# Four-direction selective scan, then attention with relative positions, over images

A Trainium2 kernel in raw Bass, and a series of changes to it. Each change is traced through the code, then its result is given.

Each engine loops over four images; an image passes through group norm, a gated convolution, a selective scan, an output projection, and attention with 12 heads. The scan has 96 items, six tiles of 16 states. For each item the tensor engine broadcasts a B row into `banks(0)` and a C row into one of two bank pairs; the scalar engine copies B to `BSB` and writes the decay to `DA`; `DBU` is formed, on the GPSIMD engine for all items but the first; and the vector engine scans into `HS` and multiplies by C into `HC`. The tensor engine sums `HC` in `banks(6)`, and the scalar engine saves that sum to `YSB` after every 32 items. Counting semaphores such as `scan_done`, `hc_ready` and `acc_done` order each write against the reads of the same slot or bank.

## The inputs

The reference program's inputs, by name, type and shape:

~~~text
x: float32 [4, 32, 32, 384]
L0_conv_in_proj_w: float32 [384, 384]
L0_conv_conv_w: float32 [192, 1, 3, 3]
L0_conv_conv_b: float32 [192]
L0_conv_x_proj_w: float32 [4, 56, 192]
L0_conv_dt_projs_w: float32 [4, 192, 24]
L0_conv_dt_projs_b: float32 [4, 192]
L0_conv_A_logs: float32 [768, 16]
L0_conv_Ds: float32 [768]
L0_conv_out_norm_g: float32 [192]
L0_conv_out_norm_b: float32 [192]
L0_conv_out_proj_w: float32 [384, 192]
L1_conv_w_qkv: float32 [384, 1152]
L1_conv_b_qkv: float32 [1152]
L1_conv_w_proj: float32 [384, 384]
L1_conv_b_proj: float32 [384]
L1_conv_rel_pos_h: float32 [95, 32]
L1_conv_rel_pos_w: float32 [95, 32]
~~~

## The kernel

This version passes the check below. Parts that the changes do not touch are left out, as marked.

~~~python
from contextlib import ExitStack
import concourse.bass as bass
from concourse import mybir
P = 128
B, IMG, C = 4, 32, 384
L = IMG * IMG
CT = C // P
HALF = L // 2
DI, NST, RANK, DIRS = 192, 16, 24, 4
SEQ = DIRS * DI // P
XT = 64
ITEMS = SEQ * NST
NH, HD = 12, 32
HG = P // HD
GROUPS = NH // HG
QB = L // P
STEPS = QB * HG
REL = 2 * IMG - 1
ATT_SCALE = float(HD) ** -0.5
GN_EPS = 1e-5
LN_EPS = 1e-5
SMALL = 2.0 ** -7
DT_AT, EXP_AT, LN_AT, SERIES_AT, SERIES_END_AT, THIRD_AT, PICK_AT, DELTA_AT, DU_AT = 6, 7, 9, 7, 8, 11, 9, 11, 13
C_LAG, ACC_LAG = 3, 5
A_LOG_MAX = 80.0
TILE_ORDER = [0, 3, 1, 4, 2, 5]
F32 = mybir.dt.float32
BF16 = mybir.dt.bfloat16
U8 = mybir.dt.uint8
ALU = mybir.AluOpType
ACT = mybir.ActivationFunctionType
AX_X = mybir.AxisListType.X
KEPT = {
    "group_mean": (3 * P, C), "ident": (P, P), "to_low": (P, P), "to_high": (P, P), "turn": (P, P),
    "chan_mean": (P, P), "head_rows": (NH, C), "rel_h": (P, REL * HG), "rel_w": (P, REL * HG),
}
SCAN_MATS = {"w_in": (3 * P, C), "w_xdbl": (3 * P, 2 * P), "w_dt": (P, SEQ * P)}
ATT_MATS = {"w_qkv": (3 * P, 3 * C), "cos": (P, L), "sin": (P, L)}
TAIL_MATS = {"w_out": (2 * P, C), "w_proj": (3 * P, C)}
COLS = {
    "conv_w": 2 * 9, "conv_b": 2, "dt_b": SEQ, "a_log": SEQ * NST, "skip": 2 * DIRS,
    "norm_g": 2, "norm_b": 2, "b_qkv": 9, "b_proj": 3,
}
class Signal:
    def __init__(self, sem, per_image, unit=1):
        self.sem, self.per_image, self.unit = sem, per_image, unit
    def after(self, b, n):
        return n * self.unit
def build(nc, x, mats, cols, sel_in, onehot, out):
    ctx = ExitStack()
    with ctx:
        def sb(name, shape, dt=F32):
            return ctx.enter_context(nc.sbuf_tensor(name, shape, dt))
        def signal(name, per_image, unit=1):
            return Signal(ctx.enter_context(nc.semaphore(name)), per_image, unit)
        X = sb("residual", [P, CT, L])
        XN = sb("normed", [P, CT, L])
        W = {}
        for name, (rows, width) in (KEPT | TAIL_MATS).items():
            W[name] = sb(name, [min(rows, P), max(rows // P, 1), width])
        COL = {name: sb(name, [P, width]) for name, width in COLS.items()}
        one = sb("one", [P, 1])
        eps = sb("eps", [P, 1])
        a_neg = sb("a_neg", [P, SEQ * NST])
        a_low = sb("a_low", [P, SEQ * NST])
        a_inf = sb("a_inf", [P, SEQ * NST])
        skip_sum = sb("skip_sum", [P, 2])
        bk_scaled = sb("bk_scaled", [P, GROUPS])
        bn = sb("bn", [P, CT, 2, 6])
        mv = sb("mv", [P, CT, 2])
        gs = sb("gs", [P, CT, 2])
        g_tmp = sb("g_tmp", [P, CT])
        g_rstd = sb("g_rstd", [P, CT])
        neg_max = sb("neg_max", [P, 4])
        row_sum = sb("row_sum", [P, QB, NH])
        M0 = -(-max(sum(max(rows // P, 1) * width for rows, width in ATT_MATS.values()),
                    sum(max(rows // P, 1) * width for rows, width in SCAN_MATS.values()) + 3 * NST * P // 2) // HALF)
        arena = sb("arena", [P, M0 * HALF + 34 * L])
        PS = ctx.enter_context(nc.psum_tensor("PS", [P, 8 * HALF], F32))
        def banks(k, n=2):
            return PS[:, k * HALF:(k + n) * HALF]
        PADDED = PS[:, 2 * HALF:2 * HALF + (IMG // 2 + 2) * IMG]
        def place_mats(which, at):
            for name, (rows, width) in which.items():
                k = max(rows // P, 1)
                W[name] = arena[:, at:at + k * width].rearrange("p (k c) -> p k c", k=k)
                at += k * width
            return at
        at = place_mats(SCAN_MATS, 0)
        SEL = arena[0:3 * 2 * NST, at:at + 3 * NST * P // 2].bitcast(BF16).rearrange("p (s c) -> p s c", c=P)
        place_mats(ATT_MATS, 0)
        def from_mats(k, n=1):
            o = M0 * HALF + k * L
            return arena[:, o:o + n * L].rearrange("p (n l) -> p n l", n=n)
        U, YSB, ZS, DTS = from_mats(0, 3), from_mats(3, 3), from_mats(6, 2), from_mats(8)[:, 0, :]
        BCS = from_mats(9, 2).rearrange("p n l -> p (n l)").bitcast(BF16).rearrange("p (g l) -> p g l", g=4)
        DELTA, DU = from_mats(11, 2), from_mats(13, 2)
        SE, SQ3, SR = [from_mats(15 + k)[:, 0, :] for k in range(3)]
        MASK = from_mats(18)[:, 0, 0:L // 4].bitcast(U8)
        R3, R_HC = 3, 4
        HS, DA, BSB, DBU, HC = (from_mats(19, 2), from_mats(21, 3), from_mats(24, R3), from_mats(27, R3),
                                from_mats(30, R_HC))
        CONV = from_mats(19, 2)
        BCP = from_mats(21, 2).rearrange("p n l -> p (n l)").bitcast(BF16)[:, 0:3 * L].rearrange(
            "p (a l) -> p a l", a=3)
        REST = from_mats(23, 2)
        YF, SQ, RSTD = from_mats(11, 2), from_mats(13, 2), from_mats(15)[:, 0, :]
        QX, KX = from_mats(19, HG), from_mats(23, HG)
        V = from_mats(0, 3).rearrange("p n l -> p (n l)").rearrange("p (t c) -> p t c", t=QB)
        OT = from_mats(3, 3)
        PR = from_mats(6, 2)
        QKC = from_mats(8, 3)
        RELC = from_mats(30, 4).rearrange("p (g a) l -> p g a l", g=2)
        PT = from_mats(11, 8).rearrange("p n l -> p (n l)").rearrange("p (s j t q) -> p s j t q", s=2, j=HG, t=QB)
        RAW = [from_mats(k)[:, 0, h * HALF:(h + 1) * HALF] for k in (27, 17) for h in range(2)]
        RT1, RT2 = [from_mats(28 + k)[:, 0, :].rearrange("p (s l) -> p s l", s=2) for k in range(2)]
        OUT = from_mats(27, 3)
        RT = from_mats(10)[:, 0, :]
# ... lines 119 to 121 left out
        a_exp = ctx.enter_context(nc.semaphore("a_exp"))
        image_done = ctx.enter_context(nc.semaphore("image_done"))
        clearing = ctx.enter_context(nc.semaphore("clearing"))
        image_open = ctx.enter_context(nc.semaphore("image_open"))
# ... lines 126 to 130 left out
        out_stored = ctx.enter_context(nc.semaphore("out_stored"))
        conv_input_done = ctx.enter_context(nc.semaphore("conv_input_done"))
# ... lines 133 to 208 left out
        def steps(eng, sig, b):
            count = [0]
            def link(ins):
                count[0] += 1
                ins.then_inc(sig.sem, 1)
                eng.wait_ge(sig.sem, sig.after(b, count[0]))
            return link
        per_image = range(x_loaded.sem.num, act_step.sem.num + 1)
        def leave_image(eng, b):
            eng.sem_inc(image_done, 1)
            eng.wait_ge(image_open, b + 1)
        PREPARED = [(0, "q"), (0, "k"), (1, "q"), (2, "q"), (1, "k"), (2, "k")]
        PLACE = {(0, "q"): 0, (0, "k"): 1, (1, "q"): 0, (2, "q"): 2, (1, "k"): 1, (2, "k"): 1}
        JOBS = [[(kind, n) for kind in ("proj", "turn", "rel") for n in range(4)],
# ... lines 223 to 226 left out
        START = [(m, ()) for m in range(5)] + [(5, (0,)), (6, ()), (7, (1,)), (8, (2,)), (9, (3,)), (10, (4,)),
                                               (11, (5,)), (None, (6, 7))]
        JOB_AT = [{2 + m * 7 // 5: m for m in range(len(JOBS[1]))}, {6 + 4 * m: m for m in range(len(JOBS[2]))}, {}]
        ROPE_FOR, REL_FOR = [4, 10, 12], [4, 12, 12]
        def job_bank(phase, m):
            return 7 if phase else 4 + m % 4
        def last_use(n):
            return n - 4 if n < 6 else n - 2
        LATE = [("sums", 0), ("norm", 0, 0), ("norm", 1, 0), ("sums", 1), ("norm", 0, 1), ("norm", 1, 1),
                ("next",), None, None, ("sums", 2), ("norm", 2, 0), ("proj", 0, 0), ("proj", 1, 0), ("proj", 2, 0)]
        LATE_AT = {2 * m + 2: job for m, job in enumerate(LATE) if job}
        def norm_count(g, h):
            return 2 * h + g + 1 if g < 2 else 5 + h
        N_COLUMNS = len(COLS) + 1
        LATER = [name for name in KEPT if name != "group_mean"]
        N_CONST = len(LATER) + len(TAIL_MATS)
        block = ctx.enter_context(nc.Block())
        @block.sync
        def _(sp):
            def load_mats(which, sig):
                for name in which:
                    rows = which[name][0]
                    at = W[name][:, :, :] if name in KEPT or name in TAIL_MATS else W[name]
                    sp.dma_start(at, mats[name].rearrange("(k p) c -> p k c", k=max(rows // P, 1))
                                 ).then_inc(sig.sem, 16)
            def load_scan(i, sig):
                sp.dma_start(XN[:, :, :], x[bass.ds(i, 1), :, :].rearrange("o (k p) l -> p (o k) l", p=P)
                             ).then_inc(sig.sem, 16)
                load_mats(SCAN_MATS, sig)
                sp.dma_start(SEL, sel_in).then_inc(sig.sem, 16)
# ... lines 257 to 265 left out
            with sp.Fori(0, B) as b:
# ... lines 267 to 269 left out
                for part, ready in enumerate((bc_hi, bc_mid, bc_split)):
                    sp.wait_ge(ready.sem, ready.after(b, 1))
                    for g in range(4):
                        sp.dma_start(BCS[32 * part:32 * part + 32, g, :], BCP[32 * g:32 * g + 32, part, :]
                                     ).then_inc(bcs_loaded.sem, 16)
                sp.wait_ge(acc_done.sem, acc_done.after(b, ITEMS))
                load_mats(ATT_MATS, att_loaded)
                for j in range(HG):
                    sp.dma_start(KX[HD:3 * HD, j, :], onehot).then_inc(onehot_loaded.sem, 16)
                def operands(g, j):
                    rows = slice(HD * j, HD * j + HD)
                    return [(QX[0:HD, j, :], QKC[rows, PLACE[g, "q"], :]),
                            (KX[0:HD, j, :], QKC[rows, PLACE[g, "k"], :]),
                            (QX[HD:2 * HD, j, :], RELC[j::HG, g // 2, 0, :]),
                            (QX[2 * HD:3 * HD, j, :], RELC[j::HG, g // 2, 1, :])]
# ... lines 285 to 308 left out
        def _(pe):
            pe.wait_ge(columns.sem, 16 * N_COLUMNS)
            def half_product(dst, h, pairs):
                for k, (lhs, rhs) in enumerate(pairs):
                    last = pe.matmul(dst, lhs, rhs(h), start=(k == 0), stop=(k == len(pairs) - 1))
                return last
            def product(dst, pairs):
                for h in range(2):
                    for k, (lhs, rhs) in enumerate(pairs):
                        last = pe.matmul(dst[:, h * HALF:(h + 1) * HALF], lhs, rhs(h),
                                         start=(k == 0), stop=(k == len(pairs) - 1))
                return last
            def flat(ap):
                return lambda h: ap[:, h * HALF:(h + 1) * HALF]
            def turned(ap):
                return lambda h: ap.rearrange("p (w h) -> p h w", h=IMG)[:, h * (IMG // 2):(h + 1) * (IMG // 2), :]
            def group_stats(ready, done, n, bank):
                pe.wait_ge(ready.sem, n)
                for m in range(CT):
                    near = [k for k in range(CT) if abs(k - m) <= 1]
                    for k in near:
                        last = pe.matmul(PS[:, bank * HALF + 2 * m:bank * HALF + 2 * m + 2],
                                         W["group_mean"][:, k, m * P:(m + 1) * P], mv[:, k, :],
                                         start=(k == near[0]), stop=(k == near[-1]), skip_group_check=True)
                last.then_inc(done.sem, 1)
            group_stats(first_gn[0], first_gn[1], 1, 7)
            pe.wait_ge(xn_first.sem, 1)
            pe.wait_ge(first_mats.sem, first_mats.after(0, len(SCAN_MATS) + 1))
            xn = [flat(XN[:, k, :]) for k in range(CT)]
            def conv_input():
                product(banks(4), [(W["w_in"][:, k, 0:P], xn[k]) for k in range(CT)]).then_inc(conv_input_done, 1)
            conv_input()
            with pe.Fori(0, B) as b:
                pe.wait_ge(pads_zero.sem, pads_zero.after(b, 1))
                for part, row, first_row, n_rows in ((0, 1, 0, 15), (0, 16, 15, 2), (1, 0, 15, 16), (1, 16, 31, 1)):
                    for k in range(CT):
                        last = pe.matmul(PADDED[XT * part:XT * part + XT, row * IMG:(row + n_rows) * IMG],
                                         W["w_in"][:, k, P:DI], XN[:, k, first_row * IMG:(first_row + n_rows) * IMG],
                                         start=(k == 0), stop=(k == CT - 1), skip_group_check=True)
                last.then_inc(xh_psum.sem, 1)
                for c0, rows, bank in ((DI, P, 0), (DI + P, XT, 6)):
                    last = product(banks(bank)[0:rows, :],
                                   [(W["w_in"][:, k, c0:c0 + rows], xn[k]) for k in range(CT)])
                last.then_inc(z_psum.sem, 1)
                def x_proj(which, k):
                    for h in range(2):
                        last = pe.matmul(banks(4 + 2 * which + h, 1), W["w_xdbl"][:, k, which * P:(which + 1) * P],
                                         U[:, k, h * HALF:(h + 1) * HALF], start=(k == 0), stop=(k == 2),
                                         skip_group_check=True)
                    return last
                slot = [0]
                def b_slot():
                    if slot[0]:
                        pe.wait_ge(bslot_free.sem, bslot_free.after(b, slot[0]))
                    slot[0] += 1
                def dt_product(s):
                    b_slot()
                    t = TILE_ORDER[s]
                    product(banks(0), [(W["w_dt"][:, 0, t * P:(t + 1) * P], flat(DTS))]
                            ).then_inc(bslot_full.sem, 1)
                def broadcast(dst, i, c):
                    s, n = divmod(i, NST)
                    t = TILE_ORDER[s]
                    return product(dst, [(SEL[:, (t % 3) * NST + n, :], flat(BCS[0:96, 2 * (t // 3) + c, :]))])
                def c_product(i):
                    if i >= 2:
                        pe.wait_ge(hc_ready.sem, hc_ready.after(b, i - 1))
                    broadcast(banks(2 + 2 * (i % 2)), i, 1).then_inc(cslot_full.sem, 1)
                def accumulate(i):
                    pe.wait_ge(hc_ready.sem, hc_ready.after(b, i + 1))
                    pair, k = divmod(i, 2 * NST)
                    if k == 0 and pair:
                        pe.wait_ge(y_saved.sem, y_saved.after(b, pair))
                    for h in range(2):
                        last = pe.matmul(banks(6)[:, h * HALF:(h + 1) * HALF], W["ident"][:, 0, :],
                                         HC[:, i % R_HC, h * HALF:(h + 1) * HALF],
                                         start=(k == 0), stop=(k == 2 * NST - 1), skip_group_check=True)
                    last.then_inc(acc_done.sem, 1)
                pe.wait_ge(z_read.sem, z_read.after(b, 1))
                pe.wait_ge(u_ready.sem, u_ready.after(b, 1))
# ... lines 389 to 398 left out
                pe.wait_ge(bcs_loaded.sem, bcs_loaded.after(b, 12))
                for i in range(ITEMS):
                    s, n = divmod(i, NST)
                    b_slot()
                    broadcast(banks(0), i, 0).then_inc(bslot_full.sem, 1)
                    if n == DT_AT and s < SEQ - 1:
                        dt_product(s + 1)
                    if i >= C_LAG:
                        c_product(i - C_LAG)
                    if i >= ACC_LAG:
                        accumulate(i - ACC_LAG)
                def bank(k, h):
                    return banks(2 * k + h, 1)
                low, high, idn = W["to_low"][:, 0, :], W["to_high"][:, 0, :], W["ident"][:, 0, :]
                def add_sums(dst, h, lhs, rhs, start=False, stop=False):
                    return pe.matmul(dst, lhs, rhs(h), start=start, stop=stop, skip_group_check=True)
                for i in range(ITEMS, ITEMS + ACC_LAG):
                    if i - C_LAG < ITEMS:
                        c_product(i - C_LAG)
                    accumulate(i - ACC_LAG)
                    if i == ITEMS:
                        pe.wait_ge(bslot_free.sem, bslot_free.after(b, ITEMS + SEQ))
                        for h in range(2):
                            add_sums(bank(0, h), h, idn, flat(YSB[:, 0, :]), start=True)
                    elif i == ITEMS + 1:
                        for h in range(2):
                            add_sums(bank(0, h), h, low, turned(YSB[:, 1, :]))
                    elif i == ITEMS + 2:
                        pe.wait_ge(hc_ready.sem, hc_ready.after(b, ITEMS - 1))
                        for h in range(2):
                            add_sums(bank(1, h)[0:XT, :], h, idn[:, 0:XT], flat(YSB[:, 1, :]), start=True)
                pe.wait_ge(y_saved.sem, y_saved.after(b, 3))
                for h in range(2):
                    add_sums(bank(0, h), h, high, turned(YSB[:, 2, :]), stop=True)
                    add_sums(bank(1, h)[0:XT, :], h, low[:, 0:XT], turned(YSB[:, 2, :]), stop=True
                             ).then_inc(y_psum.sem, 1)
                cm = W["chan_mean"][:, 0, :]
                for h in range(2):
                    pe.wait_ge(yf_ready.sem, yf_ready.after(b, h + 1))
                    half_product(bank(2, h), h, [(cm, flat(YF[:, 0, :])), (cm[0:XT, :], flat(YF[0:XT, 1, :]))]
                                 ).then_inc(mean_psum.sem, 1)
                for h in range(2):
                    pe.wait_ge(sq_ready.sem, sq_ready.after(b, h + 1))
                    half_product(bank(3, h), h, [(cm, flat(SQ[:, 0, :])), (cm[0:XT, :], flat(SQ[0:XT, 1, :]))]
                                 ).then_inc(var_psum.sem, 1)
                for h in range(2):
                    pe.wait_ge(yg_ready.sem, yg_ready.after(b, h + 1))
                    for m in range(CT):
                        last = half_product(bank(m, h), h, [
                            (W["w_out"][:, 0, m * P:(m + 1) * P], flat(YF[:, 0, :])),
                            (W["w_out"][0:XT, 1, m * P:(m + 1) * P], flat(YF[0:XT, 1, :]))])
                        last.then_inc(op_psum.sem, 1)
                group_stats(gn_stats, gn_psum, 1, 6)
                pe.wait_ge(xn_ready.sem, xn_ready.after(b, 1))
                pe.wait_ge(att_loaded.sem, att_loaded.after(b, len(ATT_MATS)))
                def value_product(t, k):
                    if t >= 4 and k == 0:
                        pe.wait_ge(v_saved.sem, v_saved.after(b, t - 3))
                    last = pe.matmul(banks(t % 4, 1)[:, 0:C], XN[:, k, t * P:(t + 1) * P],
                                     W["w_qkv"][:, k, 2 * C:3 * C], start=(k == 0), stop=(k == CT - 1))
                    if k == CT - 1:
                        last.then_inc(v_psum.sem, 1)
# ... lines 461 to 498 left out
                def scores(s):
                    g, k = divmod(s, STEPS)
                    qb, j = divmod(k, HG)
                    if qb == 0:
                        pe.wait_ge(head_loaded[j].sem, head_loaded[j].after(b, 4 * (g + 1)))
                    if s >= 2:
                        pe.wait_ge(exp_done.sem, exp_done.after(b, s - 1))
                    product(banks(2 * (s % 2)), [(QX[0:3 * HD, j, qb * P:(qb + 1) * P], flat(KX[0:3 * HD, j, :]))]
                            ).then_inc(s_psum.sem, 1)
                def turn_probs(s):
                    pe.wait_ge(exp_done.sem, exp_done.after(b, s + 1))
                    if s:
                        pe.wait_ge(pt_saved.sem, pt_saved.after(b, s))
                    for t in range(QB):
                        last = pe.transpose(banks(4)[:, t * P:(t + 1) * P], PR[:, s % 2, t * P:(t + 1) * P], idn)
                    last.then_inc(pt_psum.sem, 1)
                def weigh(n):
                    g = n // QB
                    pe.wait_ge(pt_saved.sem, pt_saved.after(b, HG * (n + 1)))
                    if n:
                        pe.wait_ge(o_saved.sem, o_saved.after(b, n))
                    for t in range(QB):
                        for j in range(HG):
                            head = HG * g + j
                            last = pe.matmul(banks(6, 1)[HD * j:HD * j + HD, (n % 2) * P:(n % 2 + 1) * P],
                                             V[:, t, head * HD:(head + 1) * HD], PT[:, n % 2, j, t, :],
                                             start=(t == 0), stop=(t == QB - 1), skip_group_check=True)
                    last.then_inc(o_psum.sem, 1)
                def late(job):
# ... lines 528 to 543 left out
                    elif job[0] == "norm":
# ... lines 545 to 549 left out
                        pe.matmul(banks(7, 1), W["head_rows"][0:rows, 0, at:at + P],
                                  RT[0:rows, h * HALF:(h + 1) * HALF],
                                  start=True, stop=True).then_inc(rb_psum.sem, 1)
                    elif job[0] == "next":
                        pe.wait_ge(on_ready.sem, on_ready.after(b, 4))
# ... lines 555 to 562 left out
                def project(m, ks):
                    for k in ks:
                        last = pe.matmul(banks(m, 1), W["w_proj"][:, k, m * P:(m + 1) * P], OT[:, k, HALF:L],
                                         start=(k == 0), stop=(k == CT - 1), skip_group_check=True)
                    return last
# ... lines 568 to 602 left out
        def _(dve):
# ... lines 604 to 609 left out
            dve.tensor_reduce(skip_sum[:, :], sk, AX_X, ALU.add).then_inc(prep.sem, 1)
            dve.tensor_scalar(bk_scaled[:, :], COL["b_qkv"][:, 3:6], ATT_SCALE, None, ALU.mult).then_inc(prep.sem, 1)
            dve.wait_ge(prep.sem, 4)
            dve.wait_ge(first_x.sem, first_x.after(0, 1))
            def half_stats(src, h):
                for k in range(CT):
                    last = dve.bn_stats(bn[:, k, h, :], src[:, k, h * HALF:(h + 1) * HALF])
                return last
            def group_moments(link, stats):
                for k in range(CT):
                    last = dve.bn_aggr(mv[:, k, :], bn[:, k, :, :])
                link(last)
                link(dve.tensor_tensor(g_tmp[:, :], mv[:, :, 0], mv[:, :, 0], ALU.mult))
                dve.tensor_tensor(mv[:, :, 1], mv[:, :, 1], g_tmp[:, :], ALU.add).then_inc(stats.sem, 1)
            def group_variance(link, psum, var, n, bank):
                dve.wait_ge(psum.sem, n)
                link(dve.tensor_copy(gs[:, :, :], PS[:, bank * HALF:bank * HALF + 2 * CT].rearrange(
                    "p (m t) -> p m t", t=2)))
                link(dve.tensor_tensor(g_tmp[:, :], gs[:, :, 0], gs[:, :, 0], ALU.mult))
                link(dve.tensor_tensor(g_tmp[:, :], gs[:, :, 1], g_tmp[:, :], ALU.subtract))
                dve.tensor_scalar(g_tmp[:, :], g_tmp[:, :], GN_EPS, None, ALU.add).then_inc(var.sem, 1)
            def normalise(rstd, n, src, at=slice(0, L)):
                dve.wait_ge(rstd.sem, n)
                for k in range(CT):
                    last = dve.tensor_scalar(XN[:, k, at], src[:, k, at], gs[:, k, 0:1], g_rstd[:, k:k + 1],
                                             ALU.subtract, ALU.mult)
                return last
# ... lines 637 to 642 left out
            with dve.Fori(0, B) as b:
                link = steps(dve, dve_step, b)
                dve.memset(PADDED[0:XT, 0:IMG], 0.0)
                dve.memset(PADDED[XT:P, (IMG // 2 + 1) * IMG:(IMG // 2 + 2) * IMG], 0.0).then_inc(pads_zero.sem, 1)
                grid = banks(4).rearrange("p (h w) -> p h w", h=IMG)
                padded = PADDED.rearrange("p (h w) -> p h w", w=IMG)
                wc = COL["conv_w"]
                for m, src, rows in ((0, grid, IMG), (1, padded, IMG // 2)):
# ... lines 651 to 655 left out
                    for tap in [0, 1, 2, 3, 5, 6, 7, 8]:
# ... lines 657 to 662 left out
                        last = dve.scalar_tensor_tensor(
                            out=dst, in0=src[:, y0 + dy + m:y1 + dy + m, x0 + dx:x1 + dx],
                            scalar=wc[:, 9 * m + tap:9 * m + tap + 1], in1=dst, op0=ALU.mult, op1=ALU.add)
                    last.then_inc(conv_done.sem, 1)
                dve.wait_ge(bc_hi.sem, bc_hi.after(b, 1))
# ... lines 668 to 672 left out
                def soft_series(s):
                    dve.wait_ge(soft_e.sem, soft_e.after(b, s + 1))
                    dve.tensor_scalar(MASK, SE, SMALL, None, ALU.is_lt)
                    dve.scalar_tensor_tensor(out=SQ3, in0=SE, scalar=-1.5, in1=SE, op0=ALU.add,
                                             op1=ALU.mult).then_inc(soft_q2.sem, 1)
                def soft_series_end(s):
                    dve.wait_ge(soft_q2.sem, soft_q2.after(b, s + 1))
                    dve.scalar_tensor_tensor(out=SQ3, in0=SQ3, scalar=3.0, in1=SE, op0=ALU.add,
                                             op1=ALU.mult).then_inc(soft_q.sem, 1)
                def soft_pick(s):
                    dve.wait_ge(soft_ln.sem, soft_ln.after(b, s + 1))
                    dve.wait_ge(soft_q3.sem, soft_q3.after(b, s + 1))
                    dve.copy_predicated(DELTA[:, s % 2, :], MASK, SQ3).then_inc(soft_log.sem, 1)
                def scan(i):
                    s = i // NST
                    dve.wait_ge(da_ready.sem, da_ready.after(b, i + 1))
                    dve.wait_ge(dbu_ready.sem, dbu_ready.after(b, i + 1))
                    if i >= 2:
                        dve.wait_ge(hc_ready.sem, hc_ready.after(b, i - 1))
                    step = 1 if TILE_ORDER[s] < 3 else -1
                    dve.tensor_tensor_scan(HS[:, i % 2, ::step], DA[:, i % 3, ::step], DBU[:, i % R3, ::step],
                                           0.0, ALU.mult, ALU.add).then_inc(scan_done.sem, 1)
                def times_c(i):
                    dve.wait_ge(scan_done.sem, scan_done.after(b, i + 1))
                    dve.wait_ge(cslot_full.sem, cslot_full.after(b, i + 1))
                    if i >= R_HC:
                        dve.wait_ge(acc_done.sem, acc_done.after(b, i - R_HC + 1))
                    dve.tensor_tensor(HC[:, i % R_HC, :], HS[:, i % 2, :], banks(2 + 2 * (i % 2)), ALU.mult
                                      ).then_inc(hc_ready.sem, 1)
                soft_series(0)
                soft_series_end(0)
                dve.wait_ge(soft_q.sem, soft_q.after(b, 1))
                dve.tensor_scalar(SQ3, SQ3, 1.0 / 3.0, None, ALU.mult).then_inc(soft_q3.sem, 1)
                soft_pick(0)
                dve.wait_ge(soft_log.sem, soft_log.after(b, 1))
                dve.tensor_tensor(DELTA[:, 0, :], DELTA[:, 0, :], SR, ALU.add).then_inc(delta_ready.sem, 1)
                dve.wait_ge(delta_ready.sem, delta_ready.after(b, 1))
                dve.tensor_tensor(DU[:, 0, :], DELTA[:, 0, :], U[:, TILE_ORDER[0] % 3, :], ALU.mult
                                  ).then_inc(du_ready.sem, 1)
                dve.wait_ge(du_ready.sem, du_ready.after(b, 1))
                dve.wait_ge(bslot_free.sem, bslot_free.after(b, 1 + dt_before(0)))
                dve.tensor_tensor(DBU[:, 0, :], DU[:, 0, :], BSB[:, 0, :], ALU.mult).then_inc(dbu_ready.sem, 1)
                for i in range(ITEMS):
                    s, n = divmod(i, NST)
                    scan(i)
                    if i:
                        times_c(i - 1)
                    if s < SEQ - 1 and n == SERIES_AT:
                        soft_series(s + 1)
                    if s < SEQ - 1 and n == SERIES_END_AT:
                        soft_series_end(s + 1)
                    if s < SEQ - 1 and n == PICK_AT:
                        soft_pick(s + 1)
                times_c(ITEMS - 1)
                def half(h):
                    return slice(h * HALF, (h + 1) * HALF)
                def bank(k, h):
                    return banks(2 * k + h, 1)
                for h in range(2):
# ... lines 732 to 803 left out
                def save_turned(s):
                    n = s // HG
                    dve.wait_ge(pt_psum.sem, pt_psum.after(b, s + 1))
                    if n >= 2:
                        dve.wait_ge(o_psum.sem, o_psum.after(b, n - 1))
                    dve.tensor_copy(PT[:, n % 2, s % HG, :, :], banks(4).rearrange("p (t q) -> p t q", t=QB)
                                    ).then_inc(pt_saved.sem, 1)
# ... lines 811 to 834 left out
                def invert_sums(which):
                    last_step = (2 * STEPS, 2 * STEPS + STEPS // 2, 3 * STEPS)[which]
                    rows = row_sum[:, :, 0:2 * HG] if which == 0 else \
                        row_sum[:, (which - 1) * QB // 2:which * QB // 2, 2 * HG:3 * HG]
                    dve.wait_ge(exp_done.sem, exp_done.after(b, last_step))
                    dve.reciprocal(rows, rows).then_inc(rs_ready.sem, 1)
                for m in range(len(JOBS[0])):
                    job(0, m)
                for s in range(STEPS * GROUPS):
# ... lines 844 to 847 left out
                    dve.tensor_reduce(neg_max[:, s % 4:s % 4 + 1], banks(2 * (s % 2)), AX_X, ALU.max,
                                      negate=True).then_inc(max_done.sem, 1)
                    if k - 1 in JOB_AT[g]:
                        job(g + 1, JOB_AT[g][k - 1])
# ... lines 852 to 873 left out
        def _(act):
            act.wait_ge(columns.sem, 16 * N_COLUMNS)
            act.wait_ge(prep.sem, 1)
            act.activation(a_neg[:, :], a_low[:, :], ACT.Exp).then_inc(a_exp, 1)
            act.wait_ge(a_exp, 1)
            act.mul(a_neg[:, :], a_neg[:, :], -1.0).then_inc(prep.sem, 1)
# ... lines 880 to 883 left out
            act.wait_ge(a_exp, 2)
            act.activation(g_rstd[:, :], g_rstd[:, :], ACT.Exp, scale=-0.5).then_inc(first_gn[3].sem, 1)
            with act.Fori(0, B) as b:
                link = steps(act, act_step, b)
                def by_column(ap):
                    return ap.rearrange("p (h w) -> p w h", h=IMG)
                def grid(ap):
                    return ap.rearrange("p (w h) -> p w h", h=IMG)
# ... lines 892 to 901 left out
                act.activation(ZS[:, 0, :], banks(0), ACT.Silu)
                act.activation(ZS[0:XT, 1, :], banks(6)[0:XT, :], ACT.Silu).then_inc(z_read.sem, 1)
                act.activation(grid(U[XT:P, 1, :]), by_column(CONV[0:XT, 0, :]), ACT.Silu)
                act.activation(grid(U[0:XT, 2, :]), by_column(CONV[XT:P, 0, :]), ACT.Silu)
# ... lines 906 to 913 left out
                act.wait_ge(xdbl_psum.sem, xdbl_psum.after(b, 1))
                act.activation(DTS, banks(4), ACT.Copy).then_inc(dts_saved.sem, 1)
                slot = [0]
                def soft(s):
                    t = TILE_ORDER[s]
                    slot[0] += 1
                    act.wait_ge(bslot_full.sem, bslot_full.after(b, slot[0]))
                    bias = COL["dt_b"][:, t:t + 1]
                    if s:
                        act.wait_ge(delta_ready.sem, delta_ready.after(b, s))
                    link(act.activation(SE, banks(0), ACT.Abs, bias=bias))
                    act.activation(SR, banks(0), ACT.Relu, bias=bias).then_inc(bslot_free.sem, 1)
                def soft_exp(s):
                    act.activation(SE, SE, ACT.Exp, scale=-1.0).then_inc(soft_e.sem, 1)
                def soft_log1p(s):
                    act.wait_ge(soft_e.sem, soft_e.after(b, s + 1))
                    act.activation(DELTA[:, s % 2, :], SE, ACT.Ln, bias=one[:, 0:1]).then_inc(soft_ln.sem, 1)
                def soft_third(s):
                    act.wait_ge(soft_q.sem, soft_q.after(b, s + 1))
                    act.activation(SQ3, SQ3, ACT.Copy, scale=1.0 / 3.0).then_inc(soft_q3.sem, 1)
                def decay(i):
                    s, n = divmod(i, NST)
                    if n == 0:
                        act.wait_ge(delta_ready.sem, delta_ready.after(b, s + 1))
                    if i >= 3:
                        act.wait_ge(scan_done.sem, scan_done.after(b, i - 2))
                    at = TILE_ORDER[s] * NST + n
                    act.activation(DA[:, i % 3, :], DELTA[:, s % 2, :], ACT.Exp, bias=a_inf[:, at:at + 1],
                                   scale=a_neg[:, at:at + 1]).then_inc(da_ready.sem, 1)
                act.wait_ge(xdbl_psum.sem, xdbl_psum.after(b, 2))
                act.activation(BCP[:, 0, :], banks(6), ACT.Copy).then_inc(bc_hi.sem, 1)
                soft(0)
                soft_exp(0)
                soft_log1p(0)
                for i in range(ITEMS):
                    s, n = divmod(i, NST)
                    slot[0] += 1
                    act.wait_ge(bslot_full.sem, bslot_full.after(b, slot[0]))
                    if i >= R3:
                        act.wait_ge(dbu_ready.sem, dbu_ready.after(b, i - R3 + 1))
                    act.activation(BSB[:, i % R3, :], banks(0), ACT.Copy).then_inc(bslot_free.sem, 1)
                    decay(i)
                    if n == DT_AT and s < SEQ - 1:
                        soft(s + 1)
                    if n == EXP_AT and s < SEQ - 1:
                        soft_exp(s + 1)
                    if n == LN_AT and s < SEQ - 1:
                        soft_log1p(s + 1)
                    if n == THIRD_AT and s < SEQ - 1:
                        soft_third(s + 1)
                    pair, k = divmod(i, 2 * NST)
                    if (k == ACC_LAG - 1 and pair) or i == ITEMS - 1:
                        done = pair if i != ITEMS - 1 else pair + 1
                        act.wait_ge(acc_done.sem, acc_done.after(b, 2 * NST * done))
                        act.activation(YSB[:, done - 1, :], banks(6), ACT.Copy).then_inc(y_saved.sem, 1)
                def half(h):
                    return slice(h * HALF, (h + 1) * HALF)
                for h in range(2):
                    act.wait_ge(yc_ready.sem, yc_ready.after(b, h + 1))
                    act.activation(SQ[:, 0, half(h)], YF[:, 0, half(h)], ACT.Square)
                    act.activation(SQ[0:XT, 1, half(h)], YF[0:XT, 1, half(h)], ACT.Square).then_inc(sq_ready.sem, 1)
                for h in range(2):
                    act.wait_ge(var_psum.sem, var_psum.after(b, h + 1))
                    link(act.activation(RSTD[:, half(h)], banks(6 + h, 1), ACT.Ln, bias=eps[:, 0:1]))
                    act.activation(RSTD[:, half(h)], RSTD[:, half(h)], ACT.Exp, scale=-0.5).then_inc(rstd_ready.sem, 1)
                def group_rstd(n):
                    act.wait_ge(gn_var.sem, gn_var.after(b, n))
                    link(act.activation(g_rstd[:, :], g_tmp[:, :], ACT.Ln))
                    act.activation(g_rstd[:, :], g_rstd[:, :], ACT.Exp, scale=-0.5).then_inc(gn_rstd.sem, 1)
                group_rstd(1)
                def save_v(t):
                    act.wait_ge(v_psum.sem, v_psum.after(b, t + 1))
                    act.activation(V[:, t, :], banks(t % 4, 1)[:, 0:C], ACT.Copy).then_inc(v_saved.sem, 1)
                def job(phase, m):
                    kind, n = JOBS[phase][m]
                    if kind != "proj":
                        return
                    act.wait_ge(proj_psum.sem, proj_psum.after(b, n + 1))
                    if n >= 4:
                        act.wait_ge(turn_psum.sem, turn_psum.after(b, last_use(n) + 1))
                        act.wait_ge(cos_done.sem, cos_done.after(b, last_use(n) + 1))
                    g, side = PREPARED[n // 2]
                    bias = COL["b_qkv"][:, g:g + 1] if side == "q" else bk_scaled[:, g:g + 1]
                    act.activation(RAW[n if n < 4 else n % 2], banks(job_bank(phase, m), 1), ACT.Identity, bias=bias,
                                   scale=1.0 if side == "q" else ATT_SCALE).then_inc(raw_saved.sem, 1)
                def save_turned(s):
                    n = s // HG
                    act.wait_ge(pt_psum.sem, pt_psum.after(b, s + 1))
                    if n >= 2:
                        act.wait_ge(o_psum.sem, o_psum.after(b, n - 1))
                    act.activation(PT[:, n % 2, s % HG, :, :], banks(4).rearrange("p (t q) -> p t q", t=QB),
                                   ACT.Copy).then_inc(pt_saved.sem, 1)
                def save_sums(n):
                    g, qb = divmod(n, QB)
                    act.wait_ge(o_psum.sem, o_psum.after(b, n + 1))
                    act.activation(OT[:, g, qb * P:(qb + 1) * P], banks(6, 1)[:, (n % 2) * P:(n % 2 + 1) * P],
                                   ACT.Copy).then_inc(o_saved.sem, 1)
                for m, blocks in START:
                    if m is not None:
# ... lines 1013 to 1015 left out
                for s in range(STEPS * GROUPS):
# ... lines 1017 to 1022 left out
                    act.activation(PR[:, s % 2, :], banks(2 * (s % 2)), ACT.Exp, bias=neg_max[:, s % 4:s % 4 + 1],
                                   accum_out=row_sum[:, qb, at:at + 1]).then_inc(exp_done.sem, 1)
                    if k - 1 in JOB_AT[g]:
                        job(g + 1, JOB_AT[g][k - 1])
# ... lines 1027 to 1036 left out
        def _(pool):
            with pool.Fori(0, B) as b:
                def delta(s):
                    pool.wait_ge(soft_log.sem, soft_log.after(b, s + 1))
                    pool.tensor_tensor(DELTA[:, s % 2, :], DELTA[:, s % 2, :], SR, ALU.add
                                       ).then_inc(delta_ready.sem, 1)
                def times_u(s):
                    pool.wait_ge(delta_ready.sem, delta_ready.after(b, s + 1))
                    pool.tensor_tensor(DU[:, s % 2, :], DELTA[:, s % 2, :], U[:, TILE_ORDER[s] % 3, :], ALU.mult
                                       ).then_inc(du_ready.sem, 1)
                pool.wait_ge(dbu_ready.sem, dbu_ready.after(b, 1))
                for i in range(1, ITEMS):
# ... lines 1049 to 1052 left out
                    if i >= R3:
                        pool.wait_ge(scan_done.sem, scan_done.after(b, i - R3 + 1))
                    pool.tensor_tensor(DBU[:, i % R3, :], DU[:, s % 2, :], BSB[:, i % R3, :], ALU.mult
                                       ).then_inc(dbu_ready.sem, 1)
# ... lines 1057 to 1075 left out
def dt_before(i):
    s, n = divmod(i, NST)
    return 1 + s + (1 if n > DT_AT and s < SEQ - 1 else 0)
def kernel(x, L0_conv_in_proj_w, L0_conv_conv_w, L0_conv_conv_b, L0_conv_x_proj_w, L0_conv_dt_projs_w,
# ... lines 1080 to 1087 left out
    def halves(v, twice=False):
        v = np.asarray(v)
        o = np.zeros((P, 2) + v.shape[1:], f)
        o[:, 0] = v[:P]
        o[:XT, 1] = v[P:]
        if twice:
            o[XT:, 1] = v[P:]
        return o
    def tiles(v):
        return np.ascontiguousarray(np.asarray(v).reshape(-1, P).T)
# ... lines 1098 to 1164 left out
    def given(name, a, dtype=f):
        a = np.ascontiguousarray(a, dtype)
        arrays[name] = a
        return nc.dram_tensor(name, a.shape, mybir.dt.from_np(a.dtype), kind="ExternalInput").ap()
# ... lines 1169 to 1173 left out
    out_ap = nc.dram_tensor("out_t", (B, C, L), F32, kind="ExternalOutput").ap()
# ... lines 1175 to 1179 left out
~~~

## The check

Each version is built for the chip and then run in the instruction-level simulator with its race detector on. The run must end, and the outputs must be finite and agree with the reference within bounds. A version can fail by a data race (a PSUM bank conflict among them), a semaphore race, a deadlock, NaN or inf, wrong values, a read of memory that it has not written, or a refusal by the build. The simulator fills memory that was never written with NaN and refuses most reads of bytes that still belong to an earlier tile.

## Change 1, to the kernel above

~~~diff
--- before.py
+++ after.py
@@ -423,10 +423,9 @@
                     elif i == ITEMS + 1:
                         for h in range(2):
                             add_sums(bank(0, h), h, low, turned(YSB[:, 1, :]))
-                    elif i == ITEMS + 2:
-                        pe.wait_ge(hc_ready.sem, hc_ready.after(b, ITEMS - 1))
-                        for h in range(2):
-                            add_sums(bank(1, h)[0:XT, :], h, idn[:, 0:XT], flat(YSB[:, 1, :]), start=True)
+                pe.wait_ge(hc_ready.sem, hc_ready.after(b, ITEMS))
+                for h in range(2):
+                    add_sums(bank(1, h)[0:XT, :], h, idn[:, 0:XT], flat(YSB[:, 1, :]), start=True)
                 pe.wait_ge(y_saved.sem, y_saved.after(b, 3))
                 for h in range(2):
                     add_sums(bank(0, h), h, high, turned(YSB[:, 2, :]), stop=True)
~~~

The change moves the `YSB[:, 1, :]` products into `bank(1, h)` from the `i == ITEMS + 2` branch to after the tail loop, and raises their `hc_ready` wait to `ITEMS`. Two things are to be checked: whether every `times_c` read of `bank(1, h)` is complete before these products write it, and whether `YSB[:, 1, :]` is saved and its `start=True` products precede the `stop=True` ones.

`bank(1, h)` is `banks(2 + h, 1)`, PSUM banks 2 and 3. `c_product(i)` writes `banks(2 + 2 * (i % 2))`, so with `ITEMS` = 96 the last reader of those banks is `times_c(94)`; `times_c(95)` reads banks 4 and 5. Each `times_c` adds one to `hc_ready`, so a count of 96 covers both. In the last tail trip `accumulate(95)` already waits for `hc_ready.after(b, i + 1)`, which is 96. The moved wait therefore holds nothing up, and every read is complete.

The scalar engine writes `YSB[:, 1, :]` at item 68, where `done` is 2, and raises `y_saved` to 2. The tensor engine waits for that count in `accumulate(64)`, where `pair` is 2 and `k` is 0, long before the tail. The moved `start=True` products stand ahead of the `y_saved.after(b, 3)` wait and of the `stop=True` products. The Trainium skill, "TensorE: Matmul & The Clock Gate", states that matmuls start and complete in program order, so `YSB[:, 2, :]` adds onto the `YSB[:, 1, :]` product.

Verdict: it passes the check.

Result: the version passed the check.

## Change 2, on top of change 1

~~~diff
--- before.py
+++ after.py
@@ -20,7 +20,8 @@
 GN_EPS = 1e-5
 LN_EPS = 1e-5
 SMALL = 2.0 ** -7
-DT_AT, EXP_AT, LN_AT, SERIES_AT, SERIES_END_AT, THIRD_AT, PICK_AT, DELTA_AT, DU_AT = 6, 7, 9, 7, 8, 11, 9, 11, 13
+DT_AT, EXP_AT, LN_AT, SERIES_AT, SERIES_END_AT, THIRD_AT, PICK_AT, DELTA_AT, DU_AT = 6, 5, 7, 6, 7, 9, 10, 12, 14
+B_AHEAD = 2
 C_LAG, ACC_LAG = 3, 5
 A_LOG_MAX = 80.0
 TILE_ORDER = [0, 3, 1, 4, 2, 5]
@@ -79,6 +80,7 @@
         PS = ctx.enter_context(nc.psum_tensor("PS", [P, 8 * HALF], F32))
         def banks(k, n=2):
             return PS[:, k * HALF:(k + n) * HALF]
+        C_PSUM, DA = banks(2), banks(4)
         PADDED = PS[:, 2 * HALF:2 * HALF + (IMG // 2 + 2) * IMG]
         def place_mats(which, at):
             for name, (rows, width) in which.items():
@@ -98,8 +100,7 @@
         SE, SQ3, SR = [from_mats(15 + k)[:, 0, :] for k in range(3)]
         MASK = from_mats(18)[:, 0, 0:L // 4].bitcast(U8)
         R3, R_HC = 3, 4
-        HS, DA, BSB, DBU, HC = (from_mats(19, 2), from_mats(21, 3), from_mats(24, R3), from_mats(27, R3),
-                                from_mats(30, R_HC))
+        HS, BSB, DBU, HC = from_mats(19, 2), from_mats(24, R3), from_mats(27, R3), from_mats(30, R_HC)
         CONV = from_mats(19, 2)
         BCP = from_mats(21, 2).rearrange("p n l -> p (n l)").bitcast(BF16)[:, 0:3 * L].rearrange(
             "p (a l) -> p a l", a=3)
@@ -689,14 +690,14 @@
                     if i >= 2:
                         dve.wait_ge(hc_ready.sem, hc_ready.after(b, i - 1))
                     step = 1 if TILE_ORDER[s] < 3 else -1
-                    dve.tensor_tensor_scan(HS[:, i % 2, ::step], DA[:, i % 3, ::step], DBU[:, i % R3, ::step],
+                    dve.tensor_tensor_scan(HS[:, i % 2, ::step], DA[:, ::step], DBU[:, i % R3, ::step],
                                            0.0, ALU.mult, ALU.add).then_inc(scan_done.sem, 1)
                 def times_c(i):
                     dve.wait_ge(scan_done.sem, scan_done.after(b, i + 1))
                     dve.wait_ge(cslot_full.sem, cslot_full.after(b, i + 1))
                     if i >= R_HC:
                         dve.wait_ge(acc_done.sem, acc_done.after(b, i - R_HC + 1))
-                    dve.tensor_tensor(HC[:, i % R_HC, :], HS[:, i % 2, :], banks(2 + 2 * (i % 2)), ALU.mult
+                    dve.tensor_tensor(HC[:, i % R_HC, :], HS[:, i % 2, :], C_PSUM, ALU.mult
                                       ).then_inc(hc_ready.sem, 1)
                 soft_series(0)
                 soft_series_end(0)
@@ -934,37 +935,43 @@
                     s, n = divmod(i, NST)
                     if n == 0:
                         act.wait_ge(delta_ready.sem, delta_ready.after(b, s + 1))
-                    if i >= 3:
-                        act.wait_ge(scan_done.sem, scan_done.after(b, i - 2))
+                    if i >= 1:
+                        act.wait_ge(scan_done.sem, scan_done.after(b, i))
                     at = TILE_ORDER[s] * NST + n
-                    act.activation(DA[:, i % 3, :], DELTA[:, s % 2, :], ACT.Exp, bias=a_inf[:, at:at + 1],
+                    act.activation(DA, DELTA[:, s % 2, :], ACT.Exp, bias=a_inf[:, at:at + 1],
                                    scale=a_neg[:, at:at + 1]).then_inc(da_ready.sem, 1)
                 act.wait_ge(xdbl_psum.sem, xdbl_psum.after(b, 2))
                 act.activation(BCP[:, 0, :], banks(6), ACT.Copy).then_inc(bc_hi.sem, 1)
-                soft(0)
-                soft_exp(0)
-                soft_log1p(0)
-                for i in range(ITEMS):
+                def take_b(i):
                     s, n = divmod(i, NST)
                     slot[0] += 1
                     act.wait_ge(bslot_full.sem, bslot_full.after(b, slot[0]))
                     if i >= R3:
                         act.wait_ge(dbu_ready.sem, dbu_ready.after(b, i - R3 + 1))
                     act.activation(BSB[:, i % R3, :], banks(0), ACT.Copy).then_inc(bslot_free.sem, 1)
-                    decay(i)
                     if n == DT_AT and s < SEQ - 1:
                         soft(s + 1)
+                soft(0)
+                soft_exp(0)
+                soft_log1p(0)
+                for i in range(B_AHEAD):
+                    take_b(i)
+                for i in range(ITEMS):
+                    s, n = divmod(i, NST)
+                    decay(i)
+                    pair, k = divmod(i, 2 * NST)
+                    if (k == ACC_LAG - 1 and pair) or i == ITEMS - 1:
+                        done = pair if i != ITEMS - 1 else pair + 1
+                        act.wait_ge(acc_done.sem, acc_done.after(b, 2 * NST * done))
+                        act.activation(YSB[:, done - 1, :], banks(6), ACT.Copy).then_inc(y_saved.sem, 1)
+                    if i + B_AHEAD < ITEMS:
+                        take_b(i + B_AHEAD)
                     if n == EXP_AT and s < SEQ - 1:
                         soft_exp(s + 1)
                     if n == LN_AT and s < SEQ - 1:
                         soft_log1p(s + 1)
                     if n == THIRD_AT and s < SEQ - 1:
                         soft_third(s + 1)
-                    pair, k = divmod(i, 2 * NST)
-                    if (k == ACC_LAG - 1 and pair) or i == ITEMS - 1:
-                        done = pair if i != ITEMS - 1 else pair + 1
-                        act.wait_ge(acc_done.sem, acc_done.after(b, 2 * NST * done))
-                        act.activation(YSB[:, done - 1, :], banks(6), ACT.Copy).then_inc(y_saved.sem, 1)
                 def half(h):
                     return slice(h * HALF, (h + 1) * HALF)
                 for h in range(2):
~~~

The change puts `DA` in `banks(4)` as one buffer, makes `times_c` read `C_PSUM`, and has the scalar engine run `take_b` two items ahead of `decay`. Two things are to be checked: whether `take_b`, `soft` and the shifted softplus steps keep every semaphore wait satisfiable, and whether `c_product` writes the banks that `times_c` reads and leaves `DA` intact.

`take_b(i)` copies item `i` and, at `n == DT_AT` (6), calls `soft(s + 1)`. The tensor engine fills `banks(0)` in the same order, so the `bslot_full` and `bslot_free` counts line up. `soft_exp` runs in scalar trip 16s + 5 for the vector engine's trip 16s + 6; `soft_third` in trip 16s + 9 needs `soft_q` from vector trip 16s + 7. These waits can be met.

`DA` is banks 4 and 5. `c_product` still writes `banks(2 + 2 * (i % 2))`, so `c_product(1)`, in tensor trip 4, writes banks 4 and 5. Its `if i >= 2` skips the `hc_ready` wait. The `b_slot()` before it needs five `bslot_free`, the fifth from `take_b(3)`, queued behind `decay(1)`, which waits for `scan_done` 1. That proves `scan(0)` ended and says nothing of `scan(1)`, which reads `DA` in bank 4. Write and read can collide.

A second fault is that `times_c(1)` reads `C_PSUM`, which never receives item 1's product. It waits for the `cslot_full` that `c_product(1)` raises, so the collision is met first.

Verdict: it fails with a data race.

Result: the version failed with a data race.

~~~text
PsumBankConflict: PSUM bank conflict (core 0): PE WRITE(PS) and the earlier DVE READ(PS) both use PSUM bank 4, partitions 0-31, and nothing orders them: the earlier instruction is DVE instruction #56 and engine PE is only synchronized with DVE instructions through #55. Two engines may not access one 2048-byte PSUM bank within the same 32-partition quadrant at the same time, reads included and whether or not their bytes overlap (here partitions 0-127 on DVE and 0-127 on PE): the bank is one single-ported RAM per partition and the hardware does not arbitrate. On trn2 the NEFF runs to completion and NRT reports TRAINIUM_NC_ERROR_TYPE_PSUM_COLLISION (NRT_EXEC_COMPLETED_WITH_ERR, code 1004), a colliding read can return corrupted data and a colliding Activation or DVE write is mostly dropped; measured for every pairing of a PE write, an Activation read or write and a DVE read or write in one block, clean across quadrants and across banks. Order the two with a semaphore wait, or put them on different banks. (neuron-cc's scheduler fences such pairs, in a pass concourse does not run; Tile serializes the accesses to each PSUM bank.)
[cut]
~~~

## Change 3, on top of change 1

~~~diff
--- before.py
+++ after.py
@@ -20,7 +20,8 @@
 GN_EPS = 1e-5
 LN_EPS = 1e-5
 SMALL = 2.0 ** -7
-DT_AT, EXP_AT, LN_AT, SERIES_AT, SERIES_END_AT, THIRD_AT, PICK_AT, DELTA_AT, DU_AT = 6, 7, 9, 7, 8, 11, 9, 11, 13
+DT_AT, EXP_AT, LN_AT, SERIES_AT, SERIES_END_AT, THIRD_AT, PICK_AT, DELTA_AT, DU_AT = 6, 5, 7, 6, 7, 9, 10, 12, 14
+B_AHEAD = 2
 C_LAG, ACC_LAG = 3, 5
 A_LOG_MAX = 80.0
 TILE_ORDER = [0, 3, 1, 4, 2, 5]
@@ -79,6 +80,7 @@
         PS = ctx.enter_context(nc.psum_tensor("PS", [P, 8 * HALF], F32))
         def banks(k, n=2):
             return PS[:, k * HALF:(k + n) * HALF]
+        C_PSUM, DA = banks(2), banks(4)
         PADDED = PS[:, 2 * HALF:2 * HALF + (IMG // 2 + 2) * IMG]
         def place_mats(which, at):
             for name, (rows, width) in which.items():
@@ -98,8 +100,7 @@
         SE, SQ3, SR = [from_mats(15 + k)[:, 0, :] for k in range(3)]
         MASK = from_mats(18)[:, 0, 0:L // 4].bitcast(U8)
         R3, R_HC = 3, 4
-        HS, DA, BSB, DBU, HC = (from_mats(19, 2), from_mats(21, 3), from_mats(24, R3), from_mats(27, R3),
-                                from_mats(30, R_HC))
+        HS, BSB, DBU, HC = from_mats(19, 2), from_mats(24, R3), from_mats(27, R3), from_mats(30, R_HC)
         CONV = from_mats(19, 2)
         BCP = from_mats(21, 2).rearrange("p n l -> p (n l)").bitcast(BF16)[:, 0:3 * L].rearrange(
             "p (a l) -> p a l", a=3)
@@ -371,9 +372,9 @@
                     t = TILE_ORDER[s]
                     return product(dst, [(SEL[:, (t % 3) * NST + n, :], flat(BCS[0:96, 2 * (t // 3) + c, :]))])
                 def c_product(i):
-                    if i >= 2:
-                        pe.wait_ge(hc_ready.sem, hc_ready.after(b, i - 1))
-                    broadcast(banks(2 + 2 * (i % 2)), i, 1).then_inc(cslot_full.sem, 1)
+                    if i >= 1:
+                        pe.wait_ge(hc_ready.sem, hc_ready.after(b, i))
+                    broadcast(C_PSUM, i, 1).then_inc(cslot_full.sem, 1)
                 def accumulate(i):
                     pe.wait_ge(hc_ready.sem, hc_ready.after(b, i + 1))
                     pair, k = divmod(i, 2 * NST)
@@ -689,14 +690,14 @@
                     if i >= 2:
                         dve.wait_ge(hc_ready.sem, hc_ready.after(b, i - 1))
                     step = 1 if TILE_ORDER[s] < 3 else -1
-                    dve.tensor_tensor_scan(HS[:, i % 2, ::step], DA[:, i % 3, ::step], DBU[:, i % R3, ::step],
+                    dve.tensor_tensor_scan(HS[:, i % 2, ::step], DA[:, ::step], DBU[:, i % R3, ::step],
                                            0.0, ALU.mult, ALU.add).then_inc(scan_done.sem, 1)
                 def times_c(i):
                     dve.wait_ge(scan_done.sem, scan_done.after(b, i + 1))
                     dve.wait_ge(cslot_full.sem, cslot_full.after(b, i + 1))
                     if i >= R_HC:
                         dve.wait_ge(acc_done.sem, acc_done.after(b, i - R_HC + 1))
-                    dve.tensor_tensor(HC[:, i % R_HC, :], HS[:, i % 2, :], banks(2 + 2 * (i % 2)), ALU.mult
+                    dve.tensor_tensor(HC[:, i % R_HC, :], HS[:, i % 2, :], C_PSUM, ALU.mult
                                       ).then_inc(hc_ready.sem, 1)
                 soft_series(0)
                 soft_series_end(0)
@@ -934,37 +935,43 @@
                     s, n = divmod(i, NST)
                     if n == 0:
                         act.wait_ge(delta_ready.sem, delta_ready.after(b, s + 1))
-                    if i >= 3:
-                        act.wait_ge(scan_done.sem, scan_done.after(b, i - 2))
+                    if i >= 1:
+                        act.wait_ge(scan_done.sem, scan_done.after(b, i))
                     at = TILE_ORDER[s] * NST + n
-                    act.activation(DA[:, i % 3, :], DELTA[:, s % 2, :], ACT.Exp, bias=a_inf[:, at:at + 1],
+                    act.activation(DA, DELTA[:, s % 2, :], ACT.Exp, bias=a_inf[:, at:at + 1],
                                    scale=a_neg[:, at:at + 1]).then_inc(da_ready.sem, 1)
                 act.wait_ge(xdbl_psum.sem, xdbl_psum.after(b, 2))
                 act.activation(BCP[:, 0, :], banks(6), ACT.Copy).then_inc(bc_hi.sem, 1)
-                soft(0)
-                soft_exp(0)
-                soft_log1p(0)
-                for i in range(ITEMS):
+                def take_b(i):
                     s, n = divmod(i, NST)
                     slot[0] += 1
                     act.wait_ge(bslot_full.sem, bslot_full.after(b, slot[0]))
                     if i >= R3:
                         act.wait_ge(dbu_ready.sem, dbu_ready.after(b, i - R3 + 1))
                     act.activation(BSB[:, i % R3, :], banks(0), ACT.Copy).then_inc(bslot_free.sem, 1)
-                    decay(i)
                     if n == DT_AT and s < SEQ - 1:
                         soft(s + 1)
+                soft(0)
+                soft_exp(0)
+                soft_log1p(0)
+                for i in range(B_AHEAD):
+                    take_b(i)
+                for i in range(ITEMS):
+                    s, n = divmod(i, NST)
+                    decay(i)
+                    pair, k = divmod(i, 2 * NST)
+                    if (k == ACC_LAG - 1 and pair) or i == ITEMS - 1:
+                        done = pair if i != ITEMS - 1 else pair + 1
+                        act.wait_ge(acc_done.sem, acc_done.after(b, 2 * NST * done))
+                        act.activation(YSB[:, done - 1, :], banks(6), ACT.Copy).then_inc(y_saved.sem, 1)
+                    if i + B_AHEAD < ITEMS:
+                        take_b(i + B_AHEAD)
                     if n == EXP_AT and s < SEQ - 1:
                         soft_exp(s + 1)
                     if n == LN_AT and s < SEQ - 1:
                         soft_log1p(s + 1)
                     if n == THIRD_AT and s < SEQ - 1:
                         soft_third(s + 1)
-                    pair, k = divmod(i, 2 * NST)
-                    if (k == ACC_LAG - 1 and pair) or i == ITEMS - 1:
-                        done = pair if i != ITEMS - 1 else pair + 1
-                        act.wait_ge(acc_done.sem, acc_done.after(b, 2 * NST * done))
-                        act.activation(YSB[:, done - 1, :], banks(6), ACT.Copy).then_inc(y_saved.sem, 1)
                 def half(h):
                     return slice(h * HALF, (h + 1) * HALF)
                 for h in range(2):
~~~

The change keeps `DA` and the C product in one PSUM buffer each, `banks(4)` and `C_PSUM`, and runs `take_b` two items ahead of `decay`. Two things are to be checked: whether the `hc_ready` and `scan_done` waits order each reuse of `C_PSUM` and `DA` without a cycle, and whether the new order of `take_b`, `soft` and the `YSB` save protects `BSB`, `SE`, `SR` and `DELTA`.

`c_product(i)` writes banks 2 and 3 after `hc_ready` at `i`, so `times_c(i - 1)` has read them; `times_c(i)` waits for `cslot_full` at `i + 1`. `decay(i)` writes banks 4 and 5 after `scan_done` at `i`, so `scan(i - 1)` has read them; `scan(i)` waits for `da_ready` at `i + 1`. `c_product(i - 1)` sits in tensor trip `i + 2` and needs `take_b` of item `i + 1`, or `i + 2` when `dt_product` comes between. Those stand in scalar trips `i - 1` and `i`, which need nothing in the vector queue later than `scan(i - 1)`. `scan(i)` needs `decay(i)`, queued behind `take_b(i + 1)`, whose product the tensor engine issues in trip `i + 1`, behind `c_product(i - 3)`, which needs `times_c(i - 4)`. There is no cycle. After the loop, the `hc_ready` wait at `ITEMS` holds the `bank(1, h)` products until `times_c(95)` has read `C_PSUM`.

`take_b(i)` rewrites its `BSB` slot after `dbu_ready` at `i - 2`, so item `i - 3` is used. `soft(s + 1)` waits for `delta_ready` at `s + 1`, raised after the add that reads `SR` and after `soft_pick(s)`, which follows the `SE` readers. `soft_log1p(s + 1)` fills the `DELTA` half of tile `s - 1`, whose scans `scan_done` has passed. The `YSB` save precedes `take_b`, whose item's product lies behind `accumulate` waiting on `y_saved`.

Verdict: it passes the check.

Result: the version passed the check.

## Change 4, on top of change 3

~~~diff
--- before.py
+++ after.py
@@ -697,7 +697,7 @@
                     dve.wait_ge(cslot_full.sem, cslot_full.after(b, i + 1))
                     if i >= R_HC:
                         dve.wait_ge(acc_done.sem, acc_done.after(b, i - R_HC + 1))
-                    dve.tensor_tensor(HC[:, i % R_HC, :], HS[:, i % 2, :], C_PSUM, ALU.mult
+                    dve.tensor_tensor(HC[:, i % R_HC, :], HS[:, i % 2, :], banks(2 + 2 * (i % 2)), ALU.mult
                                       ).then_inc(hc_ready.sem, 1)
                 soft_series(0)
                 soft_series_end(0)
~~~

The change makes `times_c` take its PSUM operand from `banks(2 + 2 * (i % 2))` in place of `C_PSUM`. Two things are to be checked: whether the banks that `times_c(i)` reads hold the product that `c_product(i)` signalled on `cslot_full` for every parity of `i`, and whether semaphores order those reads against the writes that `decay` makes to `DA`.

`c_product(i)` writes `C_PSUM`, banks 2 and 3, for every `i` and then raises `cslot_full`. `times_c(i)` now reads banks 2 and 3 for even `i` and banks 4 and 5 for odd `i`. The 48 even items get their product. The 48 odd items read `DA`: `times_c(1)` follows `scan(2)` in the vector queue, so bank 4 already holds decays of item 2. That makes `HC` wrong, but only the comparison after the run would show it.

The vector queue holds `scan(2)`, `times_c(1)`, `scan(3)`. `decay(3)` writes `DA` and waits for `scan_done` at 3, the increment of `scan(2)`, one instruction before `times_c(1)`. Ahead of it, `take_b(4)` needs `dbu_ready` at 2 and item 4's B product, which the tensor engine issues before `c_product(1)`. Neither depends on `times_c(1)`, and `decay` has no `hc_ready` wait.

So `decay(3)` can write bank 4 while `times_c(1)` reads it. The Trainium skill, "PSUM — Partial Sum Buffer", states that the hardware does not arbitrate such a pair, so this is a data race during the scan.

Verdict: it fails with a data race.

Result: the version failed with a data race.

~~~text
PsumBankConflict: PSUM bank conflict (core 0): Activation WRITE(PS) and the earlier DVE READ(PS) both use PSUM bank 4, partitions 0-31, and nothing orders them: the earlier instruction is DVE instruction #59 and engine Activation is only synchronized with DVE instructions through #58. Two engines may not access one 2048-byte PSUM bank within the same 32-partition quadrant at the same time, reads included and whether or not their bytes overlap (here partitions 0-127 on DVE and 0-127 on Activation): the bank is one single-ported RAM per partition and the hardware does not arbitrate. On trn2 the NEFF runs to completion and NRT reports TRAINIUM_NC_ERROR_TYPE_PSUM_COLLISION (NRT_EXEC_COMPLETED_WITH_ERR, code 1004), a colliding read can return corrupted data and a colliding Activation or DVE write is mostly dropped; measured for every pairing of a PE write, an Activation read or write and a DVE read or write in one block, clean across quadrants and across banks. Order the two with a semaphore wait, or put them on different banks. (neuron-cc's scheduler fences such pairs, in a pass concourse does not run; Tile serializes the accesses to each PSUM bank.)
[cut]
~~~
